# A change to a kernel

A Trainium2 kernel in raw Bass. Each change is traced through the code before it is run; then its result is given, and at the end why.

## The inputs

The reference program's inputs, by name, type and shape:

~~~text
x: float32 [12500, 64]
src: int32 [200000]
dst: int32 [200000]
edge_attr_32: float32 [200000, 32]
edge_type_8: int32 [200000]
edge_weight1: float32 [200000, 1]
L0_gnn_W1n: float32 [64, 128]
L0_gnn_b1n: float32 [128]
L0_gnn_W2n: float32 [128, 64]
L0_gnn_b2n: float32 [64]
L0_gnn_W1e: float32 [32, 64]
L0_gnn_b1e: float32 [64]
L0_gnn_W2e: float32 [64, 64]
L0_gnn_b2e: float32 [64]
L0_gnn_res_w: float32 [1]
L0_gnn_dp_scale: float32 [1]
L0_gnn_gamma: float32 [64]
L0_gnn_beta: float32 [64]
L1_gnn_weight: float32 [4, 64, 64]
L1_gnn_w_comp: float32 [8, 4]
L1_gnn_h_bias: float32 [64]
~~~

## The kernel

This version passes the check below. Parts that the changes do not touch are left out, as marked.

~~~python
import concourse.bass as bass
from concourse import mybir
from contextlib import ExitStack
def kernel_body(
    nc: bass.Bass,
    x: bass.AP,
    src: bass.AP,
    dst: bass.AP,
    edge_attr: bass.AP,
    edge_type: bass.AP,
    edge_weight: bass.AP,
    W1n: bass.AP,
    b1n: bass.AP,
    W2n: bass.AP,
    b2n: bass.AP,
    W1e: bass.AP,
    b1e: bass.AP,
    W2e: bass.AP,
    b2e: bass.AP,
    res_w: bass.AP,
    dp_scale: bass.AP,
    gamma: bass.AP,
# ... lines 23 to 27 left out
):
# ... lines 29 to 31 left out
    ALU = mybir.AluOpType
    ACT = mybir.ActivationFunctionType
    AX = mybir.AxisListType
    P = 128
    N, F = x.shape
    E, DE = edge_attr.shape
    R, B = w_comp.shape
    H = W1n.shape[1]
    SLOPE, EPS = 0.1, 1e-5
    assert F == 64 and H == P and DE * 4 == P and B == 4 and 2 * F == P
    NB = -(-N // P)
    LAST_ROWS = N - (NB - 1) * P
    PAIRS = NB // 2
    assert NB == 2 * PAIRS and PAIRS % 2 == 1
    J = 4
    ST = P * J
    FULL = E // ST
    TAIL_P = (E - FULL * ST) // J
    assert TAIL_P * J == E - FULL * ST and 0 < TAIL_P < P
    GROUP = 5
    BODY = 2 * GROUP
    BODIES = FULL // BODY
    assert FULL == BODY * BODIES
    TILES = FULL + 1
    AHEAD = 5
    assert BODY % AHEAD == 0
    CH = 7
    CHUNKS = NB // CH
    assert CH * CHUNKS == NB and CH * F <= 512
    RC = FULL // P
    R_REST = FULL - RC * P
    node_table = nc.dram_tensor("node_table", (NB * P, F), f32, kind="Internal").ap()
    rel_table = nc.dram_tensor("rel_table", (NB * P * R, F), f32, kind="Internal").ap()
    def grouped(a):
        return a[0 : FULL * ST].rearrange("(g s p j) -> g p s j", s=GROUP, p=P, j=J)
    def rest(a):
        return a[FULL * ST : E].rearrange("(p j) -> p j", j=J)
# ... lines 69 to 72 left out
    with ctx:
        def sb(name, shape, dt=f32):
            return ctx.enter_context(nc.sbuf_tensor(name, shape, dt))
        def pb(name, shape, dt=f32):
            return ctx.enter_context(nc.psum_tensor(name, shape, dt))
        def sem(name):
            return ctx.enter_context(nc.semaphore(name))
        x_sb = sb("x_sb", [P, NB, F])
        acc = sb("acc", [P, 2, (NB + 1) * P])
# ... lines 82 to 93 left out
        )
        assert at_w + 2 * CH * F <= NB * F - P
        DST, SRC, TYPE, WEIGHT = range(4)
        RCH = RC + 2
        raw_lists = acc[:, 1, 0 : 4 * RCH * ST].rearrange("p (n c e) -> p n c e", n=4, c=RCH)
        int_lists = acc[:, 1, 0 : 3 * RCH * ST].bitcast(i32).rearrange("p (n c e) -> p n c e", n=3, c=RCH)
        src_turned = acc[:, 1, 4 * RCH * ST : 4 * RCH * ST + TILES * J].bitcast(i32).rearrange("p (t j) -> p t j", j=J)
        rel_rows = acc[:, 1, 0 : CH * R * F].rearrange("p (b q) -> p b q", b=CH)
        fresh = acc[:, 1, CH * R * F : CH * (R + 1) * F].rearrange("p (b f) -> p b f", b=CH)
        rows = sb("rows", [P, BODY, J, F])
        attr = sb("attr", [P, 2, GROUP, J * DE])
        src_ix = sb("src_ix", [P, BODY, J], i32)
        rel = sb("rel", [P, TILES + 1, J])
        row_ix = sb("row_ix", [P, TILES, J], i32)
        enorm = sb("enorm", [P, TILES, J])
        x_pair = rows[:, 0, :, :].rearrange("p (k b) f -> p k (b f)", k=2)
        attrT = sb("attrT", [P, P])
        node_xT = [attrT[:], rows[:, 1, 0:2, :].rearrange("p j f -> p (j f)")]
        low = sb("low", [P, 2, 2 * P])
        hid = sb("hid", [P, 2, 2 * P])
        ident = sb("ident", [P, P])
        iota_i = work_i[:, NB * F - P : NB * F]
# ... lines 116 to 141 left out
        rel_w = sb("rel_w", [F, R, F])
        xT = sb("xT", [F, 2, P])
# ... lines 144 to 161 left out
        ps_o = [pb(f"ps_o{k}", [P, 512]) for k in range(2)]
        ps_agg0 = pb("ps_agg0", [P, 512])
        ps_agg1 = pb("ps_agg1", [P, 512])
        ps_x = pb("ps_x", [P, 512])
        ps_fin = pb("ps_fin", [P, 512])
        iota_ps = ps_x[:, 2 * P : 3 * P]
        ps_xT = ps_T[:, P : 2 * P]
        sums = [[ps_agg0, ps_agg1], [ps_agg0, ps_agg1, ps_o[0], ps_o[1], ps_z]]
        ps_span = [ps_agg0, ps_agg1]
        centred = ps_fin[:, 0 : CH * F].rearrange("p (b f) -> p b f", f=F)
        inv_std = ps_fin[:, CH * F : CH * F + CH]
        node_z = [ps_z, ps_x]
        node_psT = [ps_T, ps_agg0]
        list_banks = [ps_o[0], ps_o[1], ps_z, ps_fin]
        s_node_const = sem("s_node_const")
        s_edge_const = sem("s_edge_const")
        s_x_first = sem("s_x_first")
        s_x = sem("s_x")
        s_x_rest = sem("s_x_rest")
        s_lists = sem("s_lists")
        s_pads = sem("s_pads")
        lists_cast = sem("lists_cast")
        list_turned = sem("list_turned")
# ... lines 185 to 191 left out
        rel_made = sem("rel_made")
        rel_staged = sem("rel_staged")
# ... lines 194 to 231 left out
        added = [sem(f"added{l}") for l in range(2)]
# ... lines 233 to 241 left out
        block_copied = [sem(f"block_copied{l}") for l in range(2)]
        block_turned = [sem(f"block_turned{l}") for l in range(2)]
        chunk_zeroed = sem("chunk_zeroed")
        block = ctx.enter_context(nc.Block())
        def tile_of(i, u):
            return i * BODY + u
        def slot_of(u):
            return u % BODY
        def half_of(u):
            return (u % BODY) // GROUP
        def uses(i, u):
            return i + (u // BODY) + 1
        def next_chunk(engine, done, limit, k, work_on):
            engine.reg_load(limit, final[0:1, bass.ds(k, 1)])
            with engine.If(engine.snap(done) < engine.snap(limit)):
                work_on(engine.snap(done, min_val=0, max_val=CHUNKS - 2))
                engine.reg_add(done, done, 1)
        def remaining_chunks(engine, done, limit, work_on):
            engine.reg_load(limit, final[0:1, BODIES : BODIES + 1])
            with engine.While(lambda: engine.snap(done) < engine.snap(limit)):
                work_on(engine.snap(done, min_val=0, max_val=CHUNKS - 2))
                engine.reg_add(done, done, 1)
            work_on(CHUNKS - 1)
        def along_partitions(a):
            return a.rearrange("(p o) -> p o", o=1)
        def to_all(a, n):
            return a.rearrange("(o f) -> o f", o=1).to_broadcast([P, n])
        NODE_CONSTS = (
# ... lines 270 to 278 left out
        EDGE_CONSTS = tuple(
# ... lines 280 to 285 left out
            (b1e_c[F:P, :], along_partitions(b1e)),
            (gamma_r[:], to_all(gamma, F)),
            (beta_r[:], to_all(beta, F)),
            (hbias_r[:], to_all(h_bias, F)),
            (basis[:], rel_basis.rearrange("b i o -> i b o")),
            (wcomp_r[:].rearrange("p r b -> p (r b)"), to_all(w_comp.rearrange("r b -> (r b)"), R * B)),
        )
        ZERO_CUT = (NB + 1) * P // 2
        NORM_AFTER = 2
        FIRST = 4
        CUT = 28
        NODE_STORES = PAIRS // 2 + 1
        ALL_GATHERS = 16 * J
        LAST_TAKEN = ((127, 126, 125, TAIL_P), (120, 100, 96, TAIL_P))
        @block.sync
        def _(sp):
            x_main = x[0 : (NB - 1) * P, :].rearrange("(b p) f -> p b f", p=P)
            sp.dma_start(x_sb[:, 0:FIRST, :], x_main[:, 0:FIRST, :]).then_inc(s_x_first, 16)
            sp.dma_start(x_sb[:, FIRST:CUT, :], x_main[:, FIRST:CUT, :]).then_inc(s_x, 16)
            sp.wait_ge(s_zero, 4)
            sp.dma_start(x_sb[:, CUT : NB - 1, :], x_main[:, CUT:, :]).then_inc(s_x_rest, 16)
            sp.dma_start(x_sb[0:LAST_ROWS, NB - 1, :], x[(NB - 1) * P : N, :]).then_inc(s_x_rest, 16)
            def load_list(n, a):
                o = raw_lists if n == WEIGHT else int_lists
                sp.dma_start(
                    o[:, n, 0:RC, :], a[0 : RC * P * ST].rearrange("(c p e) -> p c e", c=RC, p=P)
                ).then_inc(s_lists, 16)
                sp.dma_start(
                    o[0:R_REST, n, RC, :], a[RC * P * ST : FULL * ST].rearrange("(p e) -> p e", e=ST)
                ).then_inc(s_lists, 16)
                sp.dma_start(
                    o[0:1, n, RC + 1, 0 : TAIL_P * J], a[FULL * ST : E].rearrange("(o e) -> o e", o=1)
                ).then_inc(s_lists, 16)
            def load_attr(h, g):
                sp.dma_start(attr[:, h, :, :], attr_groups[g]).then_inc(attr_loaded[h], 16)
            def load_attr_tail():
                sp.dma_start(attr[0:TAIL_P, 0, 0, :], attr_rest).then_inc(attr_loaded[0], 16)
            done, limit = (sp.alloc_register(f"sp_{n}") for n in ("done", "limit"))
            rel_chunks = rel_table.rearrange("(c b p r) f -> c p b (r f)", c=CHUNKS, p=P, r=R)
            out_chunks = out[0 : (CHUNKS - 1) * CH * P, :].rearrange("(c b p) f -> c p b f", b=CH, p=P)
            def store_rel(c):
                parts = [(b, b + 1) for b in range(CH)] if isinstance(c, int) else [(0, CH)]
                for lo, hi in parts:
                    sp.wait_ge(rel_staged, c * CH + hi)
                    sp.sem_inc(loads_begun, 1)
                    sp.dma_start(rel_chunks[c][:, lo:hi, :], rel_rows[:, lo:hi, :]).then_inc(table2_ready, 16)
            def store_out(c):
                sp.wait_ge(normed[1], c + 1)
                if isinstance(c, int):
                    lo, hi = c * CH, NB - 1
                    sp.dma_start(
                        out[lo * P : hi * P, :].rearrange("(b p) f -> p b f", p=P), x_sb[:, lo:hi, :]
                    ).then_inc(s_out, 16)
                    sp.dma_start(out[hi * P : N, :], x_sb[0:LAST_ROWS, hi, :]).then_inc(s_out, 16)
                    return
                sp.dma_start(out_chunks[c], x_sb[:, bass.ds(c * CH, CH), :]).then_inc(s_out, 16)
            def layer0_loads():
                sp.reg_mov(done, 0)
                with sp.Fori(0, BODIES - 1) as i:
                    for h in range(2):
                        sp.wait_ge(transposed, i * BODY + (h + 1) * GROUP)
                        load_attr(h, i * 2 + (2 + h))
                    next_chunk(sp, done, limit, i, store_rel)
                sp.wait_ge(transposed, (BODIES - 1) * BODY + GROUP)
                load_attr_tail()
            def layer1_stores():
                sp.reg_mov(done, 0)
                with sp.Fori(0, BODIES - 1) as i:
                    sp.wait_ge(added[1], i * BODY + (BODY + 1))
                    next_chunk(sp, done, limit, i + 1, store_out)
            for o, a in EDGE_CONSTS:
# ... lines 357 to 365 left out
            with sp.Fori(0, PAIRS // 2) as i:
                sp.wait_ge(node_out, i * 2 + 2)
                sp.dma_start(table_v[i], xt_all[:, bass.ds(i * 4, 4), :]).then_inc(table_ready, 16)
            sp.wait_ge(node_out, PAIRS)
            sp.dma_start(
# ... lines 371 to 378 left out
            sp.wait_ge(s_out, 16 * (CHUNKS + 1))
        @block.gpsimd
        def _(pool):
            nc.gpsimd.memset(W1n_d[:], 0.0).then_inc(s_zero, 1)
            nc.gpsimd.memset(W1e_d[:], 0.0).then_inc(s_zero, 1)
            nc.gpsimd.memset(W2e_d[:], 0.0).then_inc(s_zero, 1)
            nc.gpsimd.memset(x_sb[:, NB - 1, :], 0.0).then_inc(s_zero, 1)
            nc.gpsimd.memset(ident[:], 0.0).then_inc(s_pool, 1)
            nc.gpsimd.iota(iota_i, pattern=[[1, P]], base=0, channel_multiplier=0).then_inc(s_pool, 1)
            nc.gpsimd.memset(zero_c[:], 0.0).then_inc(s_pool, 1)
            pool.wait_ge(s_pool, 3)
            nc.gpsimd.affine_select(
                out=ident[:], in_=ident[:], compare_op=ALU.not_equal, fill=1.0, base=0,
                pattern=[[-1, P]], channel_multiplier=1,
            ).then_inc(s_pool, 1)
            nc.gpsimd.memset(ones_3[:], 1.0).then_inc(s_pool, 1)
            nc.gpsimd.memset(rel[:, FULL:, :], -1.0).then_inc(s_pads, 1)
            nc.gpsimd.memset(enorm[:, FULL:, :], 0.0).then_inc(s_pads, 1)
            nc.gpsimd.memset(src_turned[:, FULL:, :], 0).then_inc(s_pads, 1)
            nc.gpsimd.memset(row_ix[:, FULL:, :], 0).then_inc(s_pads, 1)
            def stage(q, k):
                nc.gpsimd.tensor_copy(
                    x_pair[:, k, :], x_sb[:, bass.ds(q * 2, 2), :].rearrange("p b f -> p (b f)")
                ).then_inc(node_staged, 1)
            def stage_pairs(first, end):
                with pool.Fori(first // 2, end // 2) as i:
                    for k in range(2):
                        pool.wait_ge(node_T, i * 2 + (k - 1))
                        stage(i * 2 + k, k)
# ... lines 408 to 415 left out
            stage(PAIRS - 1, 0)
            nc.gpsimd.memset(acc[0:F, 0, 0:ZERO_CUT], 0.0).then_inc(s_pool, 1)
            def gather(l, t):
                table = (node_table, rel_table)[l]
                if l == 1:
                    lists = row_ix
                else:
                    lists = src_ix if t < BODY else src_turned
                if l == 0 and t == 0:
                    pool.wait_ge(src_first, 16 * 2)
                if l == 0 and t == BODY:
                    pool.wait_ge(list_taken, 5)
                if t >= BODY:
                    pool.wait_ge((msg_ready, tile_done)[l], t + 1 - BODY)
                taken = (P,) * J if t < FULL else LAST_TAKEN[l]
                for j in range(J):
                    nc.gpsimd.indirect_dma_start(
                        rows[0 : taken[j], slot_of(t), j, :], None, table,
                        bass.IndirectOffsetOnAxis(ap=lists[0 : taken[j], t, j : j + 1], axis=0),
                    ).then_inc(gathered[l][slot_of(t)], 16)
            for l in range(2):
                ready, count = ((table_ready, 16 * NODE_STORES), (table2_ready, 16 * (CHUNKS - 1 + CH)))[l]
                pool.wait_ge(ready, count)
                if l == 1:
                    pool.wait_ge(row_taken, 4)
                for t in range(TILES):
                    gather(l, t)
        @block.scalar
        def _(act):
            act.wait_ge(s_zero, 4)
# ... lines 446 to 450 left out
            def node_copy(q, k):
                act.wait_ge(node_T, q + 1)
                nc.scalar.copy(node_xT[k], node_psT[k][:, 0:P]).then_inc(node_copied, 1)
            def node_lower(q, k):
                act.wait_ge(node_mm1, q + 1)
                nc.scalar.activation(
                    low[:, k, :], node_z[k][:, 0 : 2 * P], ACT.Identity, bias=b1n_low[:], scale=SLOPE
                ).then_inc(node_low, 1)
# ... lines 459 to 471 left out
            def edge_copy(i, u):
                act.wait_ge(transposed, tile_of(i, u) + 1)
                nc.scalar.copy(attrT[:], ps_T[:, 0:P]).then_inc(attr_copied, 1)
            def edge_lower(i, u):
                act.wait_ge(mm1_done, tile_of(i, u) + 1)
                nc.scalar.activation(
                    low[:, 0, :], ps_z[:, 0 : 2 * P], ACT.Identity, bias=b1e_low[:], scale=SLOPE
                ).then_inc(low_ready, 1)
            def step(i, u, last=TILES):
                if last is None or i * BODY + u + 2 < TILES:
                    edge_lower(i, u + 2)
                if last is None or i * BODY + u + 3 < TILES:
                    edge_copy(i, u + 3)
            copied, rooted, limit = (act.alloc_register(f"act_{n}") for n in ("copied", "rooted", "limit"))
            tabled = act.alloc_register("act_tabled")
            def root(count):
                act.wait_ge(var_ready, count)
                nc.scalar.activation(var, var, ACT.Sqrt).then_inc(std_ready, 1)
            def copy_blocks(l, c, tiles):
                if isinstance(c, int):
                    return
                act.wait_ge(added[l], tiles + 1)
                for b in range(CH):
                    act.wait_ge(block_turned[l], c * CH + (b + 1))
                    nodes = bass.ds(c * (CH * P) + b * P, P)
                    nc.scalar.copy(
                        hid[0:F, 1, (b % 2) * P : (b % 2 + 1) * P], acc[0:F, 0, nodes]
                    ).then_inc(block_copied[l], 1)
            def copy0(c, tiles):
                copy_blocks(0, c, tiles)
                if isinstance(c, int):
                    act.wait_ge(block_turned[0], c * CH + (CH + 2))
                else:
                    act.wait_ge(block_copied[0], c * CH + CH)
                nc.scalar.activation(root_ahead[:], zero_c[:], ACT.Sqrt).then_inc(root_tables, 1)
                n = (CH + isinstance(c, int)) * P
                nc.scalar.copy(
                    acc[0:F, 0, bass.ds(c * (CH * P), n)], zero_c[0:F, :].to_broadcast([F, n])
                ).then_inc(chunk_zeroed, 1)
            def roots0(c):
                for norm in range(2):
                    root(c * 2 + (norm + 1))
            def finish1(c, tiles):
                copy_blocks(1, c, tiles)
                root(c + (2 * CHUNKS + 1))
            def rel_copies(c):
                act.wait_ge(normed[0], c + 1)
                nc.scalar.copy(x_sb[:, bass.ds(c * CH, CH), :], fresh).then_inc(x_kept, 1)
                act.wait_ge(table2_ready, c * 16)
                act.sem_inc(copies_begun, 1)
                def turned(b):
                    act.wait_ge(x_turned, c * CH + (b + 1))
                    nc.scalar.copy(xT[:, b % 2, :], ps_xT[0:F, :]).then_inc(xT_ready, 1)
                turned(0)
                for b in range(CH):
                    if b + 1 < CH:
                        turned(b + 1)
                    act.wait_ge(rel_made, c * CH + (b + 1))
                    nc.scalar.copy(rel_rows[:, b, :], ps_fin[:, :]).then_inc(rel_staged, 1)
            def finish0(c):
                copy0(c, TILES)
                roots0(c)
                rel_copies(c)
            act.wait_ge(s_pads, 4)
            for n, o in ((SRC, src_turned), (WEIGHT, enorm)):
                for c, bank in enumerate(list_banks):
                    act.wait_ge(list_turned, n * 4 + c + 1)
                    t = min(P, FULL - c * P)
                    turned = bank[:, :].rearrange("p (j t) -> p t j", j=J)
                    nc.scalar.copy(o[:, c * P : c * P + t, :], turned[:, 0:t, :]).then_inc(list_taken, 1)
                nc.scalar.copy(o[0:TAIL_P, FULL, :], turned[0:TAIL_P, t, :]).then_inc(list_taken, 1)
            act.reg_mov(tabled, 0)
            act.reg_mov(copied, 0)
            act.reg_mov(rooted, 0)
            act.wait_ge(s_control, 1)
            edge_copy(0, 0)
            edge_lower(0, 0)
            edge_copy(0, 1)
            edge_lower(0, 1)
            edge_copy(0, 2)
            with act.Fori(0, BODIES - 1) as i:
                for u in range(BODY):
                    step(i, u, None)
                    if u == NORM_AFTER:
                        next_chunk(act, rooted, limit, i, roots0)
                next_chunk(act, tabled, limit, i, rel_copies)
                next_chunk(act, copied, limit, i + 1, lambda c: copy0(c, i * BODY + BODY))
            for u in range(BODY + 1):
                step(BODIES - 1, u)
                if u == NORM_AFTER:
                    next_chunk(act, rooted, limit, BODIES - 1, roots0)
            next_chunk(act, tabled, limit, BODIES - 1, rel_copies)
            remaining_chunks(act, copied, limit, finish0)
            act.reg_mov(copied, 0)
            with act.Fori(0, BODIES - 1) as i:
                next_chunk(act, copied, limit, i + 1, lambda c: finish1(c, i * BODY + BODY))
            remaining_chunks(act, copied, limit, lambda c: finish1(c, TILES))
        @block.vector
        def _(dve):
            steps = [0]
            def link(ins):
                steps[0] += 1
                ins.then_inc(s_dve, 1)
                dve.wait_ge(s_dve, steps[0])
# ... lines 576 to 579 left out
            def node_hidden(q, k):
                dve.wait_ge(node_low, q + 1)
                nc.vector.scalar_tensor_tensor(
                    hid[:, k, :], node_z[k][:, 0 : 2 * P], b1n_c[:], low[:, k, :], ALU.add, ALU.max
                ).then_inc(node_hid, 1)
            def node_store(q, k):
                dve.wait_ge(node_mm2, q + 1)
                nc.vector.tensor_tensor(
                    xt_all[:, bass.ds(q * 2, 2), :],
                    ps_o[k][:, 0 : 2 * F].rearrange("p (b f) -> p b f", b=2),
                    b2n_r[:].rearrange("p (o f) -> p o f", o=1).to_broadcast([P, 2, F]),
                    ALU.add,
                ).then_inc(node_out, 1)
# ... lines 593 to 625 left out
            nc.vector.tensor_copy(
                raw_lists[0:1, whole, RC + 1, 0 : TAIL_P * J], int_lists[0:1, whole, RC + 1, 0 : TAIL_P * J]
            ).then_inc(lists_cast, 1)
            dve.wait_ge(table_ready, 16 * NODE_STORES)
            dve.wait_ge(s_bcast, 1)
            nc.vector.tensor_copy(iota_ps, iota_f[:])
            nc.vector.tensor_scalar(shifts[:], iota_f[:, 0 : NB + 1], float(P), None, ALU.mult)
            nc.vector.tensor_copy(control[:, :, 0], ps_span[1][0:1, 0:TILES])
            nc.vector.tensor_copy(control[:, :, 1], ps_span[0][0:1, 0:TILES])
            link(nc.vector.tensor_copy(base[:], ps_span[0][:, 0:TILES]))
            def relative(o, turned, t, n):
                rows_p = o.shape[0]
                return nc.vector.tensor_tensor(
                    o, turned,
                    base[0:rows_p, t : t + n].rearrange("p (t o) -> p t o", o=1).to_broadcast([rows_p, n, J]),
                    ALU.subtract,
                )
            dve.wait_ge(s_pads, 4)
            for c, bank in enumerate(list_banks):
                dve.wait_ge(list_turned, c + 1)
                n = min(P, FULL - c * P)
                turned = bank[:, :].rearrange("p (j t) -> p t j", j=J)
                link(relative(rel[:, c * P : c * P + n, :], turned[:, 0:n, :], c * P, n))
                if n == P:
                    dve.sem_inc(rel_taken, 1)
            link(relative(rel[0:TAIL_P, FULL : FULL + 1, :], turned[0:TAIL_P, n : n + 1, :], FULL, 1))
            dve.sem_inc(rel_taken, 1)
            def row_of(o, sources, types):
                return nc.vector.scalar_tensor_tensor(o, sources, float(R), types, ALU.mult, ALU.add)
            for c, bank in enumerate(list_banks):
                dve.wait_ge(list_turned, TYPE * 4 + c + 1)
                n = min(P, FULL - c * P)
                dve.wait_ge(list_taken, c + 1 if n == P else 5)
                tiles = slice(c * P, c * P + n)
                turned = bank[:, :].rearrange("p (j t) -> p t j", j=J)
                link(row_of(row_ix[:, tiles, :], src_turned[:, tiles, :], turned[:, 0:n, :]))
                if n == P:
                    dve.sem_inc(row_taken, 1)
# ... lines 664 to 700 left out
            def span_of(i, u):
                dve.reg_load(
                    [further[u % 2], window[u % 2]],
                    control[0:1, bass.ds(tile_of(i, u), 1), :].rearrange("p o v -> p (o v)"),
                )
            def rel_of(s):
                return rel[:, bass.ds(s, 1), :].rearrange("p o j -> p (o j)")
            def one_hot(o, r):
                return nc.vector.tensor_tensor(
                    o,
                    iota_ps.rearrange("p (o n) -> p o n", o=1).to_broadcast([P, J, P]),
                    r.rearrange("p (j o) -> p j o", o=1).to_broadcast([P, J, P]),
                    ALU.is_equal,
                )
            def add_window(first, bank):
                a = acc[0:F, 0, bass.ds(first, P)]
                return nc.vector.tensor_tensor(a, a, bank[0:F, 0:P], ALU.add)
            def window_of(ring):
                return dve.snap(window[ring], min_val=0, max_val=NB * P)
            def add_sums(l, i, u, bank, last=False):
                if last or l == 1:
                    dve.wait_ge(added[l], tile_of(i, u) + 1)
                dve.wait_ge(scattered[l], tile_of(i, u) + 1)
                add_window(window_of(u % 2), bank).then_inc(added[l], 1)
            def extras(l, i, u):
                s, ring = tile_of(i, u), u % 2
                with dve.While(lambda: dve.snap(further[ring]) > 0):
                    dve.wait_ge(added[l], s + 2)
                    dve.reg_add(x_done, x_done, 1)
                    moved = rel[:, TILES, :]
# ... lines 731 to 745 left out
            def weighted_hot(o, r, s):
                weights = enorm[:, bass.ds(s, 1), :].rearrange("p o j -> p (o j)")
                for j in range(J):
                    last = nc.vector.tensor_scalar(
                        o[:, j, :], iota_ps, r[:, j : j + 1], weights[:, j : j + 1], ALU.is_equal, ALU.mult)
                return last
            def main_one_hot(i, u):
                if u > 0 or not (isinstance(i, int) and i == 0):
                    dve.wait_ge(added[0], tile_of(i, u))
                one_hot(onehot[:, u % 2, :, :], rel_of(tile_of(i, u)))
            def edge_hidden(i, u):
                dve.wait_ge(low_ready, tile_of(i, u) + 1)
                nc.vector.scalar_tensor_tensor(
                    hid[:, 0, :], ps_z[:, 0 : 2 * P], b1e_c[:], low[:, 0, :], ALU.add, ALU.max
                ).then_inc(hid_ready, 1)
            def message(i, u):
                dve.wait_ge(gathered[0][slot_of(u)], uses(i, u) * ALL_GATHERS)
                dve.wait_ge(mm2_done, tile_of(i, u) + 1)
                nc.vector.tensor_tensor(
                    msg[:, u % 2, :, :].rearrange("p j f -> p (j f)"),
                    ps_o[u % 2][:, 0 : J * F],
                    rows[:, slot_of(u), :, :].rearrange("p j f -> p (j f)"),
                    ALU.mult,
                ).then_inc(msg_ready, 1)
            def prepare0(i, u):
                span_of(i, u)
                main_one_hot(i, u)
                message(i, u)
            def step0(i, u, last=None):
                if last is None or u + 1 <= last:
                    prepare0(i, u + 1)
                if last is None or u + 2 <= last:
                    edge_hidden(i, u + 2)
                add_sums(0, i, u, sums[0][u % 2], last is not None and u == last)
                extras(0, i, u)
# ... lines 781 to 786 left out
            STEPS0, STEPS1 = 18, 9
            def over_features(ap):
                return ap.rearrange("p (b o) -> p b o", o=1).to_broadcast([P, CH, F])
            def over_blocks(ap):
                return ap.rearrange("p (o f) -> p o f", o=1).to_broadcast([P, CH, F])
            def in_chunk(c, l):
                taken = [0]
                def link_c(ins):
                    taken[0] += 1
                    ins.then_inc(chunk_steps, 1)
                    first = c * STEPS0 if l == 0 else c * STEPS1 + CHUNKS * STEPS0
                    dve.wait_ge(chunk_steps, first + taken[0])
                return link_c, taken
            def layer_norm(link_c, count, target, kept=None):
                link_c(nc.vector.tensor_reduce(mean, centred, axis=AX.X, op=ALU.add))
                link_c(nc.vector.tensor_scalar(mean, mean, 1.0 / F, None, ALU.mult))
                link_c(nc.vector.tensor_tensor(deviation, centred, over_features(mean), ALU.subtract))
                link_c(nc.vector.tensor_tensor(squares, deviation, deviation, ALU.mult))
                link_c(nc.vector.tensor_reduce(var, squares, axis=AX.X, op=ALU.add))
                nc.vector.tensor_scalar(var, var, 1.0 / F, EPS, ALU.mult, ALU.add).then_inc(var_ready, 1)
                dve.wait_ge(std_ready, count)
                link_c(nc.vector.reciprocal(inv_std, var))
                if kept is not None:
                    dve.wait_ge(x_turned, kept * CH)
                    dve.sem_inc(norms_begun, 1)
                    dve.wait_ge(x_kept, kept)
                    dve.sem_inc(norms_begun, 1)
                return nc.vector.tensor_tensor(target, deviation, over_features(inv_std), ALU.mult)
            def finish0(c):
                link_c, taken = in_chunk(c, 0)
                x_c = x_sb[:, bass.ds(c * CH, CH), :]
                dve.wait_ge(block_turned[0], c * CH + (CH + 2))
                link_c(nc.vector.scalar_tensor_tensor(
                    centred, ps_fin[:, 0 : CH * F].rearrange("p (b f) -> p b f", f=F), scale_c[:], x_c,
                    ALU.mult, ALU.add))
                link_c(layer_norm(link_c, c * 2 + 1, centred))
                link_c(nc.vector.tensor_tensor(centred, centred, over_blocks(gamma_r[:]), ALU.mult))
                link_c(nc.vector.tensor_tensor(centred, centred, over_blocks(beta_r[:]), ALU.add))
                link_c(nc.vector.tensor_tensor(centred, centred, x_c, ALU.add))
                link_c(layer_norm(link_c, c * 2 + 2, fresh, c))
                assert taken[0] == STEPS0, taken
                dve.sem_inc(fin_read[0], 1)
                dve.sem_inc(normed[0], 1)
            def finish1(c):
                link_c, taken = in_chunk(c, 1)
                dve.wait_ge(x_kept, CHUNKS)
                dve.wait_ge(block_turned[1], c * CH + (CH + 2))
                link_c(nc.vector.tensor_tensor(
                    centred, ps_fin[:, 0 : CH * F].rearrange("p (b f) -> p b f", f=F), over_blocks(hbias_r[:]), ALU.add))
                x_c = x_sb[:, bass.ds(c * CH, CH), :]
                link_c(nc.vector.scalar_tensor_tensor(centred, centred, 0.0, x_c, ALU.max, ALU.add))
                link_c(layer_norm(link_c, c + (2 * CHUNKS + 1), x_c))
                dve.sem_inc(fin_read[1], 1)
                dve.sem_inc(normed[1], 1)
                assert taken[0] == STEPS1, taken
            dve.reg_mov(done, 0)
            dve.reg_mov(x_done, 0)
# ... lines 844 to 846 left out
            with dve.Fori(0, BODIES - 1) as i:
                for u in range(BODY):
                    step0(i, u)
                    if u == NORM_AFTER:
                        next_chunk(dve, done, limit, i, finish0)
            for u in range(BODY + 1):
                step0(BODIES - 1, u, last=BODY)
# ... lines 854 to 856 left out
            def prepare1(i, u):
                s = tile_of(i, u)
                weighted_hot(onehot[:, u % AHEAD, :, :], rel_of(s), s).then_inc(hot_ready, 1)
            def add_supertile1(i, u, last=False):
                span_of(i, u)
                add_sums(1, i, u, sums[1][u % AHEAD], last)
                extras(1, i, u)
                dve.sem_inc(tile_done, 1)
# ... lines 865 to 884 left out
        def _(pe):
            pe.wait_ge(s_pool, 5)
            def node_transpose(q, k):
                pe.wait_ge(node_staged, q + 1)
                nc.tensor.transpose(node_psT[k][:, 0:P], x_pair[:, k, :], ident[:]).then_inc(node_T, 1)
            def node_first(q, k):
                pe.wait_ge(node_copied, q + 1)
                for b in range(2):
                    last = nc.tensor.matmul(
                        node_z[k][:, b * P : (b + 1) * P], W1n_d[:, b, :], node_xT[k], start=True, stop=True
                    )
                last.then_inc(node_mm1, 1)
            def node_second(q, k):
                pe.wait_ge(node_hid, q + 1)
                for b in range(2):
                    last = nc.tensor.matmul(
                        ps_o[k][:, b * F : (b + 1) * F], hid[:, k, b * P : (b + 1) * P], W2n_s[:],
                        start=True, stop=True,
                    )
                last.then_inc(node_mm2, 1)
# ... lines 905 to 930 left out
            def turn(n, c):
                bank, rows_c = list_banks[min(c, RC)], (P, R_REST, 1)[max(0, c - RC + 1)]
                m, at = (TAIL_P, R_REST) if c == RCH - 1 else (P, 0)
                by_column = raw_lists[0:rows_c, n, c, :].rearrange("p (e j) -> p e j", j=J)
                for j in range(J):
                    last = nc.tensor.matmul(
                        bank[0:m, j * P + at : j * P + at + rows_c], by_column[:, 0:m, j],
                        ident[0:rows_c, 0:rows_c], start=True, stop=True,
                    )
                return last
            def bank_free(n, c):
                if n == SRC:
                    pe.wait_ge(rel_taken, c + 1)
                elif n == TYPE:
                    pe.wait_ge(list_taken, c + 1 if c < RC else 5)
                elif n == WEIGHT:
                    pe.wait_ge(row_taken, c + 1)
# ... lines 948 to 957 left out
            def attr_transpose(i, u):
                if u % GROUP == 0:
                    pe.wait_ge(attr_loaded[half_of(u)], uses(i, u) * 16)
                nc.tensor.transpose(ps_T[:, 0:P], attr[:, half_of(u), u % GROUP, :], ident[:]).then_inc(
                    transposed, 1
                )
            def edge_first(i, u):
                pe.wait_ge(attr_copied, tile_of(i, u) + 1)
                for pr in range(2):
                    last = nc.tensor.matmul(
                        ps_z[:, pr * P : (pr + 1) * P], W1e_d[:, pr, :], attrT[:], start=True, stop=True
                    )
                last.then_inc(mm1_done, 1)
            def edge_second(i, u):
                pe.wait_ge(hid_ready, tile_of(i, u) + 1)
                nc.tensor.matmul(
                    ps_o[u % 2][:, 0 : J * F], ones_3[:], b2e_3[:], start=True, stop=False, skip_group_check=True
                )
                for pr in range(2):
                    last = nc.tensor.matmul(
                        ps_o[u % 2][:, pr * P : (pr + 1) * P], hid[:, 0, pr * P : (pr + 1) * P], W2e_d[:],
                        start=False, stop=(pr == 1), skip_group_check=True,
                    )
                last.then_inc(mm2_done, 1)
            def sum_by_target(data, hot, bank):
                for j in range(J):
                    last = nc.tensor.matmul(
                        bank[0:F, 0:P], data[:, j, :], hot[:, j, :], start=(j == 0), stop=(j == J - 1)
                    )
                return last
            def scatter(l, i, u):
# ... lines 989 to 993 left out
                else:
                    pe.wait_ge(gathered[1][slot_of(u)], uses(i, u) * ALL_GATHERS)
                    pe.wait_ge(hot_ready, s + 1)
                    data, hot, bank = rows[:, slot_of(u), :, :], onehot[:, u % AHEAD, :, :], sums[1][u % AHEAD]
                sum_by_target(data, hot, bank).then_inc(scattered[l], 1)
                with pe.While(lambda: pe.snap(further) > 0):
                    pe.reg_sub(further, further, 1)
                    pe.reg_add(x_done, x_done, 1)
                    pe.wait_ge(x_onehot_ready[l], pe.snap(x_done))
                    sum_by_target(data, onehot_x, ps_x).then_inc(x_scattered[l], 1)
            def step0(i, u, last=None):
                scatter(0, i, u)
                if last is None or u + 2 <= last:
                    edge_second(i, u + 2)
                if last is None or u + 3 <= last:
                    edge_first(i, u + 3)
                if last is None or u + 4 <= last:
                    attr_transpose(i, u + 4)
            done, limit, tabled = (pe.alloc_register(f"pe_{n}") for n in ("done", "limit", "tabled"))
            def finish(l, c):
                pe.wait_ge(fin_read[l], c + 1)
                if isinstance(c, int):
                    pe.wait_ge(added[l], TILES + 1)
                for b in range(CH):
                    if isinstance(c, int):
                        block = acc[0:F, 0, (c * CH + b) * P : (c * CH + b + 1) * P]
                    else:
                        pe.wait_ge(block_copied[l], c * CH + (b + 1))
                        block = hid[0:F, 1, (b % 2) * P : (b % 2 + 1) * P]
                    nc.tensor.matmul(
                        ps_fin[:, b * F : (b + 1) * F], block, ident[0:F, 0:F], start=True, stop=True,
                    ).then_inc(block_turned[l], 1)
            def finish0(c):
                finish(0, c)
            def finish1(c):
                finish(1, c)
            def rel_products(c):
                pe.wait_ge(normed[0], c + 1)
                pe.sem_inc(products_begun, 1)
                def turned(b):
                    nc.tensor.matmul(
                        ps_xT[0:F, :], fresh[:, b, :], ident[:], start=True, stop=True,
                    ).then_inc(x_turned, 1)
                turned(0)
                for b in range(CH):
                    pe.wait_ge(xT_ready, c * CH + (b + 1))
                    if b + 1 < CH:
                        turned(b + 1)
                    pe.wait_ge(rel_staged, c * CH + b)
                    nc.tensor.matmul(
                        ps_fin[:, :], xT[:, b % 2, :], rel_w[:].rearrange("p r f -> p (r f)"), start=True, stop=True,
                    ).then_inc(rel_made, 1)
                pe.wait_ge(rel_staged, c * CH + CH)
            def finish_whole0(c):
                finish0(c)
                rel_products(c)
            for l in range(2):
                pe.sem_inc(block_turned[l], 2)
            pe.reg_mov(done, 0)
            pe.reg_mov(tabled, 0)
            pe.reg_mov(x_done, 0)
            pe.wait_ge(s_control, 1)
            pe.wait_ge(rel_w_ready, 1)
            pe.wait_ge(s_b2e3, 16)
            pe.wait_ge(s_edge_const, 16 * len(EDGE_CONSTS))
            pe.wait_ge(list_taken, 10)
            attr_transpose(0, 0)
            edge_first(0, 0)
            attr_transpose(0, 1)
            for u in range(2):
                edge_second(0, u)
                edge_first(0, u + 1)
                attr_transpose(0, u + 2)
            with pe.Fori(0, BODIES - 1) as i:
                for u in range(BODY):
                    step0(i, u)
                next_chunk(pe, tabled, limit, i, rel_products)
                next_chunk(pe, done, limit, i + 1, finish0)
            for u in range(BODY + 1):
                step0(BODIES - 1, u, last=BODY)
            next_chunk(pe, tabled, limit, BODIES - 1, rel_products)
            remaining_chunks(pe, done, limit, finish_whole0)
            pe.reg_mov(done, 0)
            pe.reg_mov(x_done, 0)
            with pe.Fori(0, BODIES - 1) as i:
                for u in range(BODY):
                    scatter(1, i, u)
                next_chunk(pe, done, limit, i + 1, finish1)
            for u in range(BODY + 1):
                scatter(1, BODIES - 1, u)
            remaining_chunks(pe, done, limit, finish1)
_INS = ['x', 'src', 'dst', 'edge_attr_32', 'edge_type_8', 'edge_weight1', 'L0_gnn_W1n', 'L0_gnn_b1n', 'L0_gnn_W2n',
        'L0_gnn_b2n', 'L0_gnn_W1e', 'L0_gnn_b1e', 'L0_gnn_W2e', 'L0_gnn_b2e', 'L0_gnn_res_w', 'L0_gnn_dp_scale',
        'L0_gnn_gamma', 'L0_gnn_beta', 'L1_gnn_weight', 'L1_gnn_w_comp', 'L1_gnn_h_bias']
_OUTS = [((12500, 64), 'float32')]
def kernel(**inputs):
# ... lines 1090 to 1095 left out
    for name in _INS:
        a = _np.ascontiguousarray(inputs[name])
        arrays[f"in_{name}_dram"] = a
        args.append(nc.dram_tensor(f"in_{name}_dram", a.shape, _mybir.dt.from_np(a.dtype), kind="ExternalInput").ap())
    for i, (shape, dtype) in enumerate(_OUTS):
        dt = _mybir.dt.from_np(_np.dtype(dtype))
        args.append(nc.dram_tensor(f"out_{i}_dram", shape, dt, kind="ExternalOutput").ap())
# ... lines 1103 to 1107 left out
~~~

## The check

Each version is built for the chip and then run in the instruction-level simulator with its race detector on. The run must end, and the outputs must be finite and agree with the reference within bounds. A version can fail by a data race, a semaphore race, a deadlock, NaN or inf, wrong values, a read of memory that it has not written, or a refusal by the build. The simulator fills memory that was never written with NaN and refuses most reads of bytes that still belong to an earlier tile.

## Change 1, to the kernel above

~~~diff
--- before.py
+++ after.py
@@ -100,6 +100,8 @@
         src_turned = acc[:, 1, 4 * RCH * ST : 4 * RCH * ST + TILES * J].bitcast(i32).rearrange("p (t j) -> p t j", j=J)
         rel_rows = acc[:, 1, 0 : CH * R * F].rearrange("p (b q) -> p b q", b=CH)
         fresh = acc[:, 1, CH * R * F : CH * (R + 1) * F].rearrange("p (b f) -> p b f", b=CH)
+        to_turn = acc[0:F, 1, CH * (R + 1) * F : CH * (R + 1) * F + CH * P]
+        HALF = R * F // 2
         rows = sb("rows", [P, BODY, J, F])
         attr = sb("attr", [P, 2, GROUP, J * DE])
         src_ix = sb("src_ix", [P, BODY, J], i32)
@@ -292,11 +294,11 @@
         )
         ZERO_CUT = (NB + 1) * P // 2
         NORM_AFTER = 2
+        TABLE_AFTER = 6
         FIRST = 4
         CUT = 28
         NODE_STORES = PAIRS // 2 + 1
         ALL_GATHERS = 16 * J
-        LAST_TAKEN = ((127, 126, 125, TAIL_P), (120, 100, 96, TAIL_P))
         @block.sync
         def _(sp):
             x_main = x[0 : (NB - 1) * P, :].rearrange("(b p) f -> p b f", p=P)
@@ -326,7 +328,7 @@
             def store_rel(c):
                 parts = [(b, b + 1) for b in range(CH)] if isinstance(c, int) else [(0, CH)]
                 for lo, hi in parts:
-                    sp.wait_ge(rel_staged, c * CH + hi)
+                    sp.wait_ge(rel_staged, (c * CH + hi) * 2 + 2)
                     sp.sem_inc(loads_begun, 1)
                     sp.dma_start(rel_chunks[c][:, lo:hi, :], rel_rows[:, lo:hi, :]).then_inc(table2_ready, 16)
             def store_out(c):
@@ -394,8 +396,6 @@
             nc.gpsimd.memset(ones_3[:], 1.0).then_inc(s_pool, 1)
             nc.gpsimd.memset(rel[:, FULL:, :], -1.0).then_inc(s_pads, 1)
             nc.gpsimd.memset(enorm[:, FULL:, :], 0.0).then_inc(s_pads, 1)
-            nc.gpsimd.memset(src_turned[:, FULL:, :], 0).then_inc(s_pads, 1)
-            nc.gpsimd.memset(row_ix[:, FULL:, :], 0).then_inc(s_pads, 1)
             def stage(q, k):
                 nc.gpsimd.tensor_copy(
                     x_pair[:, k, :], x_sb[:, bass.ds(q * 2, 2), :].rearrange("p b f -> p (b f)")
@@ -427,11 +427,11 @@
                     pool.wait_ge(list_taken, 5)
                 if t >= BODY:
                     pool.wait_ge((msg_ready, tile_done)[l], t + 1 - BODY)
-                taken = (P,) * J if t < FULL else LAST_TAKEN[l]
+                n = P if t < FULL else TAIL_P
                 for j in range(J):
                     nc.gpsimd.indirect_dma_start(
-                        rows[0 : taken[j], slot_of(t), j, :], None, table,
-                        bass.IndirectOffsetOnAxis(ap=lists[0 : taken[j], t, j : j + 1], axis=0),
+                        rows[0:n, slot_of(t), j, :], None, table,
+                        bass.IndirectOffsetOnAxis(ap=lists[0:n, t, j : j + 1], axis=0),
                     ).then_inc(gathered[l][slot_of(t)], 16)
             for l in range(2):
                 ready, count = ((table_ready, 16 * NODE_STORES), (table2_ready, 16 * (CHUNKS - 1 + CH)))[l]
@@ -491,18 +491,14 @@
                 if isinstance(c, int):
                     return
                 act.wait_ge(added[l], tiles + 1)
-                for b in range(CH):
-                    act.wait_ge(block_turned[l], c * CH + (b + 1))
-                    nodes = bass.ds(c * (CH * P) + b * P, P)
-                    nc.scalar.copy(
-                        hid[0:F, 1, (b % 2) * P : (b % 2 + 1) * P], acc[0:F, 0, nodes]
-                    ).then_inc(block_copied[l], 1)
+                act.wait_ge(block_turned[l], c * CH + 1)
+                nc.scalar.copy(to_turn, acc[0:F, 0, bass.ds(c * (CH * P), CH * P)]).then_inc(block_copied[l], 1)
             def copy0(c, tiles):
                 copy_blocks(0, c, tiles)
                 if isinstance(c, int):
-                    act.wait_ge(block_turned[0], c * CH + (CH + 2))
+                    act.wait_ge(block_turned[0], c * CH + (CH + 1))
                 else:
-                    act.wait_ge(block_copied[0], c * CH + CH)
+                    act.wait_ge(block_copied[0], c + 1)
                 nc.scalar.activation(root_ahead[:], zero_c[:], ACT.Sqrt).then_inc(root_tables, 1)
                 n = (CH + isinstance(c, int)) * P
                 nc.scalar.copy(
@@ -526,13 +522,15 @@
                 for b in range(CH):
                     if b + 1 < CH:
                         turned(b + 1)
-                    act.wait_ge(rel_made, c * CH + (b + 1))
-                    nc.scalar.copy(rel_rows[:, b, :], ps_fin[:, :]).then_inc(rel_staged, 1)
+                    for h in range(2):
+                        act.wait_ge(rel_made, (c * CH + b) * 2 + (h + 1))
+                        half = slice(h * HALF, (h + 1) * HALF)
+                        nc.scalar.copy(rel_rows[:, b, half], ps_fin[:, half]).then_inc(rel_staged, 1)
             def finish0(c):
                 copy0(c, TILES)
                 roots0(c)
                 rel_copies(c)
-            act.wait_ge(s_pads, 4)
+            act.wait_ge(s_pads, 2)
             for n, o in ((SRC, src_turned), (WEIGHT, enorm)):
                 for c, bank in enumerate(list_banks):
                     act.wait_ge(list_turned, n * 4 + c + 1)
@@ -554,13 +552,15 @@
                     step(i, u, None)
                     if u == NORM_AFTER:
                         next_chunk(act, rooted, limit, i, roots0)
-                next_chunk(act, tabled, limit, i, rel_copies)
+                    if u == TABLE_AFTER:
+                        next_chunk(act, tabled, limit, i, rel_copies)
                 next_chunk(act, copied, limit, i + 1, lambda c: copy0(c, i * BODY + BODY))
             for u in range(BODY + 1):
                 step(BODIES - 1, u)
                 if u == NORM_AFTER:
                     next_chunk(act, rooted, limit, BODIES - 1, roots0)
-            next_chunk(act, tabled, limit, BODIES - 1, rel_copies)
+                if u == TABLE_AFTER:
+                    next_chunk(act, tabled, limit, BODIES - 1, rel_copies)
             remaining_chunks(act, copied, limit, finish0)
             act.reg_mov(copied, 0)
             with act.Fori(0, BODIES - 1) as i:
@@ -640,7 +640,7 @@
                     base[0:rows_p, t : t + n].rearrange("p (t o) -> p t o", o=1).to_broadcast([rows_p, n, J]),
                     ALU.subtract,
                 )
-            dve.wait_ge(s_pads, 4)
+            dve.wait_ge(s_pads, 2)
             for c, bank in enumerate(list_banks):
                 dve.wait_ge(list_turned, c + 1)
                 n = min(P, FULL - c * P)
@@ -815,7 +815,7 @@
             def finish0(c):
                 link_c, taken = in_chunk(c, 0)
                 x_c = x_sb[:, bass.ds(c * CH, CH), :]
-                dve.wait_ge(block_turned[0], c * CH + (CH + 2))
+                dve.wait_ge(block_turned[0], c * CH + (CH + 1))
                 link_c(nc.vector.scalar_tensor_tensor(
                     centred, ps_fin[:, 0 : CH * F].rearrange("p (b f) -> p b f", f=F), scale_c[:], x_c,
                     ALU.mult, ALU.add))
@@ -830,7 +830,7 @@
             def finish1(c):
                 link_c, taken = in_chunk(c, 1)
                 dve.wait_ge(x_kept, CHUNKS)
-                dve.wait_ge(block_turned[1], c * CH + (CH + 2))
+                dve.wait_ge(block_turned[1], c * CH + (CH + 1))
                 link_c(nc.vector.tensor_tensor(
                     centred, ps_fin[:, 0 : CH * F].rearrange("p (b f) -> p b f", f=F), over_blocks(hbias_r[:]), ALU.add))
                 x_c = x_sb[:, bass.ds(c * CH, CH), :]
@@ -1014,12 +1014,15 @@
                 pe.wait_ge(fin_read[l], c + 1)
                 if isinstance(c, int):
                     pe.wait_ge(added[l], TILES + 1)
+                else:
+                    pe.wait_ge(block_copied[l], c + 1)
+                if l == 0:
+                    pe.wait_ge(rel_staged, c * (CH * 2) + 2)
                 for b in range(CH):
                     if isinstance(c, int):
                         block = acc[0:F, 0, (c * CH + b) * P : (c * CH + b + 1) * P]
                     else:
-                        pe.wait_ge(block_copied[l], c * CH + (b + 1))
-                        block = hid[0:F, 1, (b % 2) * P : (b % 2 + 1) * P]
+                        block = to_turn[:, b * P : (b + 1) * P]
                     nc.tensor.matmul(
                         ps_fin[:, b * F : (b + 1) * F], block, ident[0:F, 0:F], start=True, stop=True,
                     ).then_inc(block_turned[l], 1)
@@ -1039,16 +1042,19 @@
                     pe.wait_ge(xT_ready, c * CH + (b + 1))
                     if b + 1 < CH:
                         turned(b + 1)
-                    pe.wait_ge(rel_staged, c * CH + b)
-                    nc.tensor.matmul(
-                        ps_fin[:, :], xT[:, b % 2, :], rel_w[:].rearrange("p r f -> p (r f)"), start=True, stop=True,
-                    ).then_inc(rel_made, 1)
-                pe.wait_ge(rel_staged, c * CH + CH)
+                    for h in range(2):
+                        pe.wait_ge(rel_staged, (c * CH + b) * 2 + (h + 1))
+                        half = slice(h * HALF, (h + 1) * HALF)
+                        nc.tensor.matmul(
+                            ps_fin[:, half], xT[:, b % 2, :], rel_w[:].rearrange("p r f -> p (r f)")[:, half],
+                            start=True, stop=True,
+                        ).then_inc(rel_made, 1)
             def finish_whole0(c):
                 finish0(c)
                 rel_products(c)
             for l in range(2):
-                pe.sem_inc(block_turned[l], 2)
+                pe.sem_inc(block_turned[l], 1)
+            pe.sem_inc(rel_staged, 2)
             pe.reg_mov(done, 0)
             pe.reg_mov(tabled, 0)
             pe.reg_mov(x_done, 0)
@@ -1067,11 +1073,13 @@
             with pe.Fori(0, BODIES - 1) as i:
                 for u in range(BODY):
                     step0(i, u)
-                next_chunk(pe, tabled, limit, i, rel_products)
+                    if u == TABLE_AFTER:
+                        next_chunk(pe, tabled, limit, i, rel_products)
                 next_chunk(pe, done, limit, i + 1, finish0)
             for u in range(BODY + 1):
                 step0(BODIES - 1, u, last=BODY)
-            next_chunk(pe, tabled, limit, BODIES - 1, rel_products)
+                if u == TABLE_AFTER:
+                    next_chunk(pe, tabled, limit, BODIES - 1, rel_products)
             remaining_chunks(pe, done, limit, finish_whole0)
             pe.reg_mov(done, 0)
             pe.reg_mov(x_done, 0)
~~~

### Trace

**1. The diff, hunk by hunk.**
- New names: `to_turn` (`acc[0:F, 1, ...]`) and `HALF`.
- `TABLE_AFTER = 6` added, `LAST_TAKEN` removed.
- `store_rel`: the `rel_staged` threshold becomes `(c * CH + hi) * 2 + 2`.
- Pool: the pad memsets of `src_turned` and `row_ix` go; `s_pads` totals 2.
- `gather`: the tail tile takes `TAIL_P` rows for each j.
- `copy_blocks`, `copy0`: one copy into `to_turn`, new `block_turned` and `block_copied` counts.
- `rel_copies`: two half copies from `ps_fin` per block.
- Scalar and vector wait for `s_pads` 2.
- Scalar loop: `rel_copies` moves to after u == 6.
- Vector `finish0` and `finish1`: threshold is now `CH + 1`.
- PE `finish`: one `block_copied` wait, a `rel_staged` wait for l == 0, block taken from `to_turn`.
- `rel_products`: two half matmuls, final wait removed.
- PE seeds: `block_turned` 1, `rel_staged` 2. `rel_products` moves to u == 6.

**2. Range of `to_turn`.** `out` is 12500 rows, so NB = 98, CH = 7, CHUNKS = 14. `HALF = R * F // 2`, and `ps_fin[:, :]` holds R*F columns of a 512-column tensor, so R = 8. `to_turn` is 4032:4928 of a row of 99*128 = 12672. `rel_rows` is 0:3584, `fresh` is 3584:4032. With four list banks, RC = 3, RCH = 5, and `src_turned` starts at 10240. It is disjoint from all three. It does overlap `raw_lists`, but those are last read by the turn matmuls, and PE's main part starts only after `pe.wait_ge(list_taken, 10)`. The first copy into `to_turn` follows `added[0]`, downstream of that. Other users of `acc` in left-out lines cannot be seen.

**3. Pads.** Does anything still read `src_turned` or `row_ix` beyond `TAIL_P` in tile FULL? The gather reads `lists[0:n, t, ...]` with n = TAIL_P. The source copy writes `o[0:TAIL_P, FULL, :]`. The tail write of `row_ix` is left out. The higher partitions of `rows` slot 0 keep finite data from an earlier tile, and `rel` = -1 with `enorm` = 0 there neutralises it. Two memsets remain on `s_pads`, matching both waits.

**4. `block_turned`, `block_copied`.** Seed 1.
- Chunk 0: scalar waits 1, met by the seed; the copy raises `block_copied` to 1; PE waits 1 and turns seven blocks, reaching 8; vector waits 0+8.
- Chunk 6: scalar waits 43 = 1+42, so all earlier reads of `to_turn` are complete; vector waits 50.
- Chunk 13 (int): PE reads `acc` directly; scalar waits 91+8 = 99 = 1+98.

Before zeroing `acc`, scalar waits for its own copy with `act.wait_ge(block_copied[0], c + 1)`. The counts close.

**5. Move to u == 6: can it hang?** PE after `step0(i, 6)` waits for `normed[0]`. Vector raises it in `finish0` after its step 2, helped by `roots0` after scalar step 2. Scalar reaches `rel_copies` after `edge_lower(8)` and `edge_copy(9)`, which need `edge_first(9)` (PE step 6) and transpose 9 (PE step 5). Both precede `rel_products`. A chunk turned at the end of body i is tabled in body i+1, and both limits are `final[i+1]`. No cycle appears. For `ps_T`, PE's transpose of tile 10 is issued before `rel_products`, while scalar's `edge_copy(10)` follows `rel_copies`. The first `turned` writes other columns with no competing `ps_T` reader, since `edge_first(9)` already waited for copy 9. The next attribute transpose follows `edge_first(10)`, whose `attr_copied` comes after `rel_copies` on ScalarE's strict FIFO.

**6. Removed final wait on `rel_staged`.** For layer 0, `pe.wait_ge(rel_staged, c * (CH * 2) + 2)` replaces it: chunk 1 needs 16 = 2+14, chunk 13 needs 184 = 2+182. For layer 1, `finish` has no such wait. But `scatter(1, ...)` waits for `gathered[1]`, the pool waits for `table2_ready` in full, and the last store waits for `(13*7+7)*2+2` = 198 = 2+196. Every half copy is finished by then, so it closes. The seed of 2 is ordered before ScalarE's first increment, which needs a later `rel_made`.

**7. Half products in `ps_fin`.** Number the halves m = (c*7+b)*2+h. PE waits `rel_staged >= m+1`. With seed 2 that means m-1 copies complete, namely copies 0 to m-2. Scalar copy m waits `rel_made >= m+1`, which is matmul m.
- m = 0: wait 1, met by the seed. Matmul 0 writes columns 0:256.
- m = 1: wait 2, also met by the seed. Matmul 1 writes 256:512. Meanwhile copy 0 is allowed as soon as matmul 0 completes and reads 0:256.
- m = 2: wait 3, so copy 0 is done. Matmul 2 writes 0:256 while copy 1 reads 256:512.
- Middle, c = 6, b = 3, h = 1: m = 91, wait 92, copies 0 to 89 done. Matmul 91 and copy 90 are both allowed.
- Last, m = 195: wait 196, copies to 193 done. Copy 194 is free to run beside it.

The bytes written and read are always different halves, so a test by address finds no overlap.

**8. Does another edge separate matmul m from copy m-1?** `ps_fin` is `[P, 512]` in fp32: 2048 bytes per partition, exactly one bank. Both halves lie in it, and both instructions touch all 128 partitions, thus the same quadrants. The Trainium skill's "PSUM — Partial Sum Buffer" says a TensorE write and a ScalarE read of one bank and quadrant at once collide even at disjoint columns, and that the guard belongs on the bank and quadrant, not the address. For odd m the halves share one block, so `pe.wait_ge(xT_ready, ...)` is already met before h = 0. For even m with b at least 1, `xT_ready` for block b comes from `turned(b)`, issued on scalar before the half copies of block b-1; it orders nothing after copy m-1. PE's only remaining wait is the `rel_staged` one. Nothing orders the pair.

The replaced code waited `rel_staged, c * CH + b` before a full-bank matmul, so every earlier read of the bank was finished.

**9. Remaining places.** Operands are legal: `to_turn` starts at partition 0 on 64 partitions and is SBUF fp32; each half is 256 columns inside one bank. `start=True` on the second half clears written-bits of the bank, but no half accumulates, so values stand. `rel_rows` reuse is still guarded by `act.wait_ge(table2_ready, c * 16)`. `extras` and `scatter` are partly left out and `kernel` too; nothing is inferred from them.

**10. Weighing.** Counts, bytes and progress close. One fault remains: from the first chunk's m = 1, PE writes a half of the `ps_fin` bank while ScalarE may read the other half, and this recurs in each chunk. It depends on the check treating a shared bank as shared memory. Data would otherwise come out right, so a pass is the alternative. The forecast is a race of the bank-conflict kind.

Verdict before the run: it fails with a data race (chance of passing: 30 in 100).

### Result

The version failed with a data race.

~~~text
PsumBankConflict: PSUM bank conflict (core 0): Activation READ(ps_fin) and the earlier PE WRITE(ps_fin) both use PSUM bank 7, partitions 0-31, and nothing orders them: the earlier instruction is PE instruction #1532 and engine Activation is only synchronized with PE instructions through #1531.
Prior Instruction I-15573 :  PE Matmult wait:S[rel_staged]>=R[PE_tmp_15570] out=[dt.float32@ps_fin_set+256:[[512, 128], [1, 256]]] in=[dt.float32@rel_w_set+256:[[512, 64], [1, 256]], dt.float32@xT_set:[[256, 64], [1, 128]]] start_tensor_calc=True stop_tensor_calc=True tile_size=(64, 128) tile_position=(0, 0)  update:S[rel_made]++1
Current Instruction I-10750 : ACT TensorCopy wait:S[rel_made]>=R[Activation_tmp_10747] out=[dt.float32@acc_set+12672:[[25344, 128], [1, 256]]] in=[dt.float32@ps_fin_set:[[512, 128], [1, 256]]]  update:S[rel_staged]++1
~~~

## Trying a fix

Step 8 found this. The prior instruction, PE's `ps_fin_set+256` write, is matmul m = 1 or a later odd m; the current one, Activation's read of `ps_fin_set`, is copy m-1. Both use bank 7. The `rel_staged` threshold must count copy m-1, so it rises by one.

~~~diff
--- before.py
+++ after.py
@@ -1044,5 +1044,5 @@
                         turned(b + 1)
                     for h in range(2):
-                        pe.wait_ge(rel_staged, (c * CH + b) * 2 + (h + 1))
+                        pe.wait_ge(rel_staged, (c * CH + b) * 2 + (h + 2))
                         half = slice(h * HALF, (h + 1) * HALF)
                         nc.tensor.matmul(
~~~

With the seed of 2, matmul m now waits for m+2, thus for copies 0 to m-1, and copy m still waits for matmul m. The two alternate on the bank without a cycle: m = 0 is met by the seed, and m = 195 waits for 197 while the total is 198. The halves, `to_turn` and the u == 6 placement stay. The main risk is a fault in left-out users of `acc` that this race hid. Chance of passing: 85 in 100.

The patched version passed the check.

The run confirms that one more counted copy orders the two accesses and that no second fault shows in this check; the patched version was not run on a chip. The patch cures the fault. It gives up the overlap of a half product with the copy of the preceding half, which one bank does not allow, and keeps the split itself. Keeping that overlap would need the halves in different banks. No run tested the other hunks alone.

## Why change 1 failed

The deciding rule, in message and PSUM page alike, is that the guard covers bank and quadrant, not columns. The passing kernel waited for `rel_staged, c * CH + b` before each full-bank matmul.

On a chip the output could be wrong if the two accesses overlap in time: for such collisions the PSUM page measures an error status and mostly wrong data for the colliding reader. Not run there.

The trace in hindsight. Steps 7 and 8 decided it; step 7 holds, and step 8 holds for the reported pair. Step 8's "Nothing orders the pair" is false for the first half of a later chunk, m = 14c with c at least 1. There `pe.wait_ge(rel_staged, c * (CH * 2) + 2)` in `finish`, which PE passes before `rel_products` of that chunk, already puts matmul m after copy m-1. Every other m from 1 on lacked the edge.

Step 5 is false in saying "`edge_lower(8)` and `edge_copy(9)`, which need `edge_first(9)` (PE step 6)". `edge_lower(8)` needs `edge_first(8)`, issued in PE step 5 as is transpose 9; the no-cycle finding stands.

The result settles step 10's doubt whether a shared bank counts as shared memory. The patched version keeps the `to_turn` copy, the removed pad memsets and the u == 6 placement, and its pass supports the conclusions of steps 2 to 5. Steps 2 and 3 stayed open on left-out lines for other `acc` users and the tail of `row_ix`.

To carry over. When a change splits a PSUM tensor into halves so that TensorE can write one while ScalarE reads the other, check that the halves lie in different banks or different quadrants, or that a wait orders each write against the read of the other half, since waits that separate only the columns do not order accesses to one bank and quadrant.
